# A change to a kernel

A Trainium2 kernel in raw Bass. Each change is traced through the code before it is run; then its result is given, and at the end why.

## The inputs

From the reference program:

~~~python
kernel_name = 'mk_decoder_postln_d1_seqx_r4_0f1b91'
~~~

The reference program's inputs, by name, type and shape:

~~~text
x: float32 [16, 256, 512]
ctx_2048: float32 [16, 256, 512]
L0_attn_Wq: float32 [512, 2048]
L0_attn_bq: float32 [2048]
L0_attn_Wk: float32 [512, 512]
L0_attn_bk: float32 [512]
L0_attn_Wv: float32 [512, 512]
L0_attn_bv: float32 [512]
L0_attn_Wo: float32 [2048, 512]
L0_attn_bo: float32 [512]
L0_xattn_w: float32 [512]
L0_xattn_u: float32 [512]
L0_ffn_W: float32 [512, 512]
L0_ffn_bias: float32 [512]
L0_ffn_rw1: float32 [64, 512]
L0_ffn_rb1: float32 [64]
L0_ffn_rw2: float32 [32, 64]
L0_ffn_rb2: float32 [32]
L0_ffn_A: float32 [16, 16, 512]
L0_ffn_B: float32 [16, 512, 16]
L0_ffn_gates: float32 [16]
~~~

## The kernel

This version passes the check below. Parts that the changes do not touch are left out, as marked.

~~~python
import numpy as np
import concourse.bass as bass
from concourse import mybir
from contextlib import ExitStack
BATCH, T, C = 16, 256, 512
H, HKV, HD = 16, 4, 128
P = 128
KC = C // P
TT = T // P
HALVES = 2
HEADS = H // HALVES
JL = HKV // HALVES
GROUP = H // HKV
SLOTS = 2 * HEADS
TURNS = BATCH // 2
ALL = BATCH * HEADS
EXP, RANK, HID = 16, 16, 64
ER = EXP * RANK // P
EPS = 1e-5
# ... lines 20 to 28 stand in the diff
Q_UNIT = [0, 1, 2, 3, 4, 6, 8, 10]
X_UNIT = {4: 5, 5: 7, 6: 9, 7: 11}
ROPES = HEADS + JL
Q_ROPE = [0, 1, 2, 3, 4, 5, 6, 8]
X_ROPE = {6: 7, 7: 9}
def decoder(nc, xt, xn, ctxt, wq, wk, wv, wo, bq, bk, bv, bo, wdec, ubon, wf, wa, wb, rw1, rw2,
# ... lines 35 to 38 left out
    with ctx:
        def sb(name, shape, dt=fp32):
            return ctx.enter_context(nc.sbuf_tensor(name, shape, dt))
        def sem(name):
            return ctx.enter_context(nc.semaphore(name))
# ... lines 44 to 61 left out
        K = [sb(f"K{i}", [P, 2, JL, T], fr) for i in "hl"]
# ... lines 63 to 67 left out
        RF = sb("RF", [P, 2, T])
        Q = [sb(f"Q{i}", [P, 2, T], fr) for i in "hl"]
# ... lines 70 to 75 left out
        XN = sb("XN", [P, 2, TT, C])
        RO = sb("RO", [P, 2, TT, C])
# ... lines 78 to 81 left out
        PS = sb("PS", [P, KC, T + 1])
        QS = sb("QS", [P, KC, T + 1])
        A2 = sb("A2", [P, KC, T])
        E2 = sb("E2", [P, KC, T])
        AD = sb("AD", [P, KC, T])
        ED = sb("ED", [P, KC, T])
        EV = sb("EV", [P, KC, T])
# ... lines 89 to 102 left out
        X2B = [b[:, :, :].rearrange("p k t -> p (k t)").rearrange("p (a c) -> p a c", a=TT) for b in (AD, ED)]
        WX = QB[:, :, :]
        WT = [a[:, :, :] for a in Q]
# ... lines 106 to 111 left out
        cut = lambda at, n, k: s_flat[:, at:at + n].rearrange("p (a k) -> p a k", k=k)
# ... lines 113 to 117 left out
        bank = [ctx.enter_context(nc.psum_tensor(f"bank{i}", [P, 512], fp32)) for i in range(8)]
        proj_ps = bank[0:2]
        s_ps, pt_ps, ot_ps, tail_ps = bank[2], bank[3], bank[4], bank[7]
        acc_ps = bank[5:7]
        const_in = sem("const_in")
        stage_in = [sem(f"stage_in{i}") for i in range(4)]
        w_hi, w_lo = sem("w_hi"), sem("w_lo")
        consts = sem("consts")
        x_in, x_hi, x_lo = sem("x_in"), sem("x_hi"), sem("x_lo")
        n_in, r_out = ([sem(f"{n}{i}") for i in range(2)] for n in ("n_in", "r_out"))
        n_sum = sem("n_sum")
        projected, evacuated, v_lo = sem("projected"), sem("evacuated"), sem("v_lo")
        swapped = [sem(f"swapped{i}") for i in range(2)]
        rotated, summed = sem("rotated"), sem("summed")
        rope_hi, rope_lo = sem("rope_hi"), sem("rope_lo")
        scored, maxed, exped, inverted, normed = (sem(n) for n in ("scored", "maxed", "exped", "inverted", "normed"))
        turned, pt_hi, pt_lo = sem("turned"), sem("pt_hi"), sem("pt_lo")
        mixed_v, ot_hi, ot_lo, wo_done = sem("mixed_v"), sem("ot_hi"), sem("ot_lo"), sem("wo_done")
        acc_read = sem("acc_read")
        x1_ve, x1_rs, x1_done = sem("x1_ve"), sem("x1_rs"), sem("x1_done")
        x1_turned, kt_copied = sem("x1_turned"), sem("kt_copied")
        v_in = sem("v_in")
# ... lines 140 to 146 stand in the diff
        f_in = [sem(f"f_in{i}") for i in range(2)]
        f_const, fb_in = sem("f_const"), sem("fb_in")
        f_turned, xt_hi, xt_lo, biased, f_ready = (sem(n) for n in ("f_turned", "xt_hi", "xt_lo", "biased", "f_ready"))
        hid_done, hid_exp, hid_1p, hid_inv, silu_done = (sem(n) for n in ("hid_done", "hid_exp", "hid_1p", "hid_inv", "silu_done"))
        low_done, logits_done, lg_b, lg_g, lg_sum = (sem(n) for n in ("low_done", "logits_done", "lg_b", "lg_g", "lg_sum"))
        top_diff, top_exp, top_sum, top_p1, top_p2 = (sem(n) for n in ("top_diff", "top_exp", "top_sum", "top_p1", "top_p2"))
        coef_parts, coef_done, weighted = sem("coef_parts"), sem("coef_done"), sem("weighted")
        wt_turned, wt_hi, wt_lo, f_mm, f_sum = (sem(n) for n in ("wt_turned", "wt_hi", "wt_lo", "f_mm", "f_sum"))
        f_ve, f_rs, f_done = sem("f_ve"), sem("f_rs"), sem("f_done")
        f_out = [sem(f"f_out{i}") for i in range(2)]
        def live(it, n, lag, step=1):
            if (n - lag) % step:
                return False
            return not isinstance(it, int) or 0 <= it * SLOTS + n - lag < ALL
        def head(hf, it, n, lag):
            return it * SLOTS + (hf * ALL + n - lag)
        def batch(hf, it, n, lag):
            return it * 2 + (hf * BATCH + (n - lag) // HEADS)
        def pair(hf, it, n, lag):
            return it + ((hf * BATCH + (n - lag) // HEADS) // 2 + 1)
        def numbered(hf, it, k, per, before, q_order, x_order):
            m, q = k % HEADS, q_order is not None
            if isinstance(it, int) and it * SLOTS + k < 0:
                at = sorted(x_order).index(m)
                return hf * BATCH * per + at, at % 2, (hf * BATCH * per + at) // 2 + 1
            last = isinstance(it, int) and it * 2 + k // HEADS == BATCH - 1
            at = (m if last else q_order[m]) if q else x_order[m]
            at += hf * BATCH * per + (k // HEADS) * per + before
            return it * (2 * per) + at, at % 2, it * per + (at // 2 + 1)
# ... lines 176 to 179 left out
        def rope_q(hf, it, k):
            return numbered(hf, it, k, ROPES, JL, Q_ROPE, None)
        def rope_x(hf, it, k):
            return numbered(hf, it, k, ROPES, JL, None, X_ROPE)
        def above(eng, s, value):
            assert isinstance(value, int) or value.min_val > 0
            if not isinstance(value, int) or value > 0:
                eng.wait_ge(s, value)
        def more(it, n):
            return not isinstance(it, int) or 0 <= it * 2 + n // HEADS + 1 < BATCH
        def extra(it, n):
            m = n % HEADS
            if m < 4 or not more(it, n):
                return None
            par = (n // HEADS + 1) % 2
            return ("V", m - 4, par) if m < 6 else ("K", m - 6, par)
        def run_slots(eng, slot, trailing):
            for hf in range(HALVES):
                peeled = PEELED[hf]
                for n in range(FIRST, peeled * SLOTS):
                    slot(hf, 0, n)
                with eng.Fori(peeled, TURNS - 1) as it:
                    for n in range(SLOTS):
                        slot(hf, it, n)
                for n in range(SLOTS + trailing[hf]):
                    slot(hf, TURNS - 1, n)
# ... lines 206 to 230 left out
        def stage_live(it, n, lag):
            return not isinstance(it, int) or 0 <= it * 2 + n - lag < BATCH
        PIECES = [list(pieces(hf)) for hf in range(HALVES)]
        NP = len(PIECES[0])
        FFN = list(ffn_pieces())
# ... lines 236 to 241 stand in the diff
            for dst, src in CONSTS:
                sp.dma_start(dst[tuple(slice(None) for _ in dst.shape)], src).then_inc(const_in, 16)
            def slot(hf, it, n):
                m = n % HEADS
                if m == 0 and more(it, n):
# ... lines 247 to 249 left out
                if live(it, n, 0):
                    r = rope_q(hf, it, n)[1]
# ... lines 252 to 254 left out
                e = extra(it, n)
                if e and e[0] == "K":
                    r = rope_x(hf, it, n)[1]
# ... lines 258 to 260 left out
                if live(it, n, 4, HEADS):
                    par = ((n - 4) // HEADS) % 2
                    b = batch(0, it, n, 4)
                    above(sp, acc_read, batch(hf, it, n, 4) - 1)
                    sp.dma_start(XN[:, par, :, :], (xn if hf == 0 else resid)[b, :, :].rearrange("(a p) c -> p a c", p=P)).then_inc(n_in[par], 16)
                if hf == 0 and live(it, n, L_TAIL + 1, HEADS):
                    par = ((n - L_TAIL - 1) // HEADS) % 2
# ... lines 268 to 280 stand in the diff
                if hf == 1:
                    sp.wait_ge(wo_done, ALL)
                    for i in range(2):
                        sp.wait_ge(r_out[i], 16 * BATCH // 2)
                for i, (_, src) in enumerate(PIECES[hf]):
# ... lines 286 to 289 left out
                    if i == 0:
                        slot(hf, 0, FIRST)
                peeled = PEELED[hf]
                for n in range(FIRST + 1, peeled * SLOTS):
                    slot(hf, 0, n)
# ... lines 295 to 301 stand in the diff
            sp.dma_start(Fb[:, :], fbias).then_inc(fb_in, 16)
            for i, (_, src) in enumerate(FFN):
                u = 2 * NP + i
                sp.wait_ge(w_lo, u - 3)
                sp.dma_start(stage[:, u % 4, :], src).then_inc(stage_in[u % 4], 16)
            def step(it, n):
                if stage_live(it, n, 0):
                    b = it * 2 + n
                    above(sp, biased, b - 1)
                    sp.dma_start(XN[:, n % 2, :, :], mixed[b, :, :].rearrange("(a p) c -> p a c", p=P)).then_inc(f_in[n % 2], 16)
                if stage_live(it, n, 4):
                    b = it * 2 + (n - 4)
                    sp.wait_ge(f_done, b + 1)
                    sp.dma_start(out[b, :, :].rearrange("(a p) c -> p a c", p=P), RO[:, n % 2, :, :]).then_inc(f_out[n % 2], 16)
# ... lines 316 to 319 left out
        def _(pe):
            def three(dst, lhs, rhs, first=True, last=True):
                nc.tensor.matmul(dst, lhs[0], rhs[0], start=first, stop=False)
                nc.tensor.matmul(dst, lhs[0], rhs[1], start=False, stop=False)
                return nc.tensor.matmul(dst, lhs[1], rhs[0], start=False, stop=last)
            def slot(hf, it, n):
                m = n % HEADS
                if live(it, n, L_S):
                    g, i = head(hf, it, n, L_S), (n - L_S) % SLOTS
                    par, j, q = i // HEADS, (i % HEADS) // GROUP, i % 2
                    pe.wait_ge(rope_lo, rope_q(hf, it, n - L_S)[0] + 1)
                    above(pe, maxed, g)
                    for t, c0, keys in ((0, 0, P), (1, P, T)):
                        last = three(s_ps[:, c0:c0 + keys], [a[:, q, t * P:(t + 1) * P] for a in Q],
                                     [a[:, par, j, 0:keys] for a in K])
                    last.then_inc(scored, 1)
                if live(it, n, 0):
                    u, place, _ = unit_q(hf, it, n)
# ... lines 338 to 341 left out
                    dst = proj_ps[place][:, 0:T]
                    for kc in range(KC):
                        last = three(dst, [w[:, m, kc, :] for w in Wq], [x[:, par, kc, :] for x in X],
                                     kc == 0, kc == KC - 1)
                    last.then_inc(projected, 1)
                e = extra(it, n)
                if e:
                    kind, tile, par = e
                    u, place, _ = unit_x(hf, it, n)
                    dst = proj_ps[place][:, 0:T]
# ... lines 352 to 361 left out
                    for kc in range(KC):
                        if kind == "V":
                            last = three(dst, [x[:, par, kc, tile * P:(tile + 1) * P] for x in X],
                                         [w[:, kc, :] for w in Wv], kc == 0, kc == KC - 1)
                        else:
                            last = three(dst, [w[:, tile, kc, :] for w in Wk],
                                         [x[:, par, kc, :] for x in X], kc == 0, kc == KC - 1)
                    last.then_inc(projected, 1)
# ... lines 370 to 377 stand in the diff
                    above(pe, pt_lo, g)
                    for k in range(3):
                        last = nc.tensor.transpose(pt_ps[:, k * P:(k + 1) * P], S[:, i % 2, k * P:(k + 1) * P], Ident[:, :])
                    last.then_inc(turned, 1)
                if live(it, n, L_PV):
                    g, i = head(hf, it, n, L_PV), (n - L_PV) % SLOTS
                    par, j = i // HEADS, (i % HEADS) // GROUP
                    pe.wait_ge(pt_lo, g + 1)
                    if i % HEADS == 0:
                        pe.wait_ge(v_lo, (batch(hf, it, n, L_PV) + 1) * TT)
                    above(pe, ot_lo, g)
                    vs = [[v[:, par, t, j * HD:(j + 1) * HD] for v in V] for t in range(TT)]
                    three(ot_ps[:, 0:T], vs[0], [a[:, i % 2, 0:T] for a in PT], True, False)
                    three(ot_ps[:, P:T], vs[1], [a[:, i % 2, T:T + P] for a in PT], False, True).then_inc(mixed_v, 1)
# ... lines 392 to 399 stand in the diff
                    pe.wait_ge(ot_lo, g + 1)
                    if isinstance(it, int) and it == 0 and n - L_WO < HEADS:
                        pe.wait_ge(w_lo, hf * NP + TT + JL + HEADS + h + 1)
                    if h == 0:
                        above(pe, acc_read, batch(hf, it, n, L_WO))
                    for t in range(TT):
                        last = three(acc_ps[t][:, :], [a[:, i % 2, t * P:(t + 1) * P] for a in OT],
                                     [w[:, h, :] for w in Wo], h == 0, h == HEADS - 1)
                    last.then_inc(wo_done, 1)
            def turn_x1(hf, it, n, t):
                b = batch(0, it, n, L_TAIL + 2)
                par = ((n - L_TAIL - 2) // HEADS) % 2
# ... lines 412 to 414 left out
                else:
                    pe.wait_ge(kt_copied, TT * b + t)
                for c in range(KC):
# ... lines 418 to 424 stand in the diff
                        pe.wait_ge(kt_copied, TT * min(b + 2, BATCH))
                    else:
                        pe.wait_ge(kt_copied, TT * b + 2 * TT)
                else:
                    pe.wait_ge(x2_sum, TT * b + t)
                for c in range(KC):
# ... lines 431 to 437 stand in the diff
                        b, par = it * 2 + (n - 3), (n - 3) % 2
                        if t == 0:
                            pe.wait_ge(wt_lo, b + 1)
# ... lines 441 to 469 left out
                if stage_live(it, n, 1):
                    b, par = it * 2 + (n - 1), (n - 1) % 2
                    pe.wait_ge(f_in[par], (it + ((n - 1) // 2 + 1)) * 16)
                    for t in range(TT):
                        above(pe, xt_lo, TT * b + (t - 1))
                        for c in range(KC):
                            last = nc.tensor.transpose(bank[t][:, c * P:(c + 1) * P], XN[:, par, t, c * P:(c + 1) * P], Ident[:, :])
# ... lines 477 to 488 left out
        def _(act):
            def copy(dst, src, **kw):
                return nc.scalar.activation(dst, src, ACT.Copy, **kw)
            def evacuate(hf, it, n, unit, rope, bias, kind=None):
                u, place, _ = unit(hf, it, n)
                q = proj_ps[place][:, 0:T]
                act.wait_ge(projected, u + 1)
                if kind is not None:
# ... lines 497 to 499 left out
                    copy(V[0][:, par, tile, :], q).then_inc(evacuated, 1)
                    return
                r, rp, _ = rope(hf, it, n)
                above(act, rotated, r - 1)
                nc.scalar.activation(QB[:, rp, :], q, ACT.Identity, bias=bias).then_inc(evacuated, 1)
            def slot(hf, it, n):
                m = n % HEADS
                if m == 1 and more(it, n):
# ... lines 508 to 511 left out
                    copy(X[0][:, (n // HEADS + 1) % 2, :, :], XR[:, :, :]).then_inc(x_hi, 1)
                if live(it, n, L_S):
                    g, i = head(hf, it, n, L_S), (n - L_S) % 2
# ... lines 515 to 519 left out
                if live(it, n, 0):
                    evacuate(hf, it, n, unit_q, rope_q, Bq[:, hf, m:m + 1])
                e = extra(it, n)
                if e:
# ... lines 524 to 526 left out
                    else:
                        evacuate(hf, it, n, unit_x, rope_x, Bk[:, hf, tile:tile + 1])
                if live(it, n, L_S):
                    g, i = head(hf, it, n, L_S), (n - L_S) % 2
# ... lines 531 to 536 stand in the diff
                    g, i = head(hf, it, n, L_T), (n - L_T) % 2
                    act.wait_ge(turned, g + 1)
                    above(act, mixed_v, g - 1)
                    copy(PT[0][:, i, :], pt_ps[:, 0:P + T]).then_inc(pt_hi, 1)
                if live(it, n, L_PV):
                    g, i = head(hf, it, n, L_PV), (n - L_PV) % SLOTS
                    act.wait_ge(mixed_v, g + 1)
                    above(act, wo_done, g - 1)
# ... lines 545 to 549 left out
            def tail(it, n, part):
                for t in range(TT):
                    if part == t and live(it, n, L_TAIL + 2, HEADS):
                        b = batch(0, it, n, L_TAIL + 2)
# ... lines 554 to 556 left out
                        copy(KT[:, :, t * P:(t + 1) * P], tail_ps[:, :].rearrange("p (c t) -> p c t", c=KC)).then_inc(kt_copied, 1)
                if part == 0 and live(it, n, L_TAIL + 4, HEADS):
                    b = batch(0, it, n, L_TAIL + 4)
                    act.wait_ge(a2_arg, b + 1)
                    nc.scalar.activation(A2[:, :, :], A2[:, :, :], ACT.Exp).then_inc(a2_done, 1)
                if part == 1 and live(it, n, L_TAIL + 4, HEADS):
                    b = batch(0, it, n, L_TAIL + 4)
                    act.wait_ge(e2_arg, b + 1)
                    nc.scalar.activation(E2[:, :, :], E2[:, :, :], ACT.Exp).then_inc(e2_done, 1)
                if part == 0 and live(it, n, L_TAIL + 5, HEADS):
                    b = batch(0, it, n, L_TAIL + 5)
                    act.wait_ge(ed_arg, b + 1)
                    nc.scalar.activation(ED[:, :, :], ED[:, :, :], ACT.Exp).then_inc(ed_done, 1)
                if part == 1 and live(it, n, L_TAIL + 5, HEADS):
                    b = batch(0, it, n, L_TAIL + 5)
                    act.wait_ge(ad_arg, b + 1)
                    nc.scalar.activation(AD[:, :, :], AD[:, :, :], ACT.Exp).then_inc(ad_done, 1)
            act.wait_ge(const_in, 16 * len(CONSTS))
            for hf in range(HALVES):
                def weight(i):
                    u = hf * NP + i
                    act.wait_ge(stage_in[u % 4], 16 * (u // 4 + 1))
                    copy(PIECES[hf][i][0][0], stage[:, u % 4, :]).then_inc(w_hi, 1)
                for i in range(NP):
                    weight(i)
                    if i == TT + JL:
                        slot(hf, 0, FIRST)
                        slot(hf, 0, FIRST + 1)
                peeled = PEELED[hf]
                for n in range(FIRST + 2, peeled * SLOTS):
                    slot(hf, 0, n)
# ... lines 588 to 594 stand in the diff
                    b = it * 2 + (n - 3)
                    act.wait_ge(wt_turned, b + 1)
                    above(act, f_mm, TT * b)
                    copy(WT[0][:, :, :], bank[7][:, :].rearrange("p (r t) -> p r t", r=ER)).then_inc(wt_hi, 1)
                if stage_live(it, n, 2):
                    b, par = it * 2 + (n - 2), (n - 2) % 2
                    above(act, f_mm, TT * (b - 1))
                    for t in range(TT):
                        act.wait_ge(f_turned, TT * b + (t + 1))
                        copy(X[0][:, par, :, t * P:(t + 1) * P], bank[t][:, :].rearrange("p (c t) -> p c t", c=KC)).then_inc(xt_hi, 1)
# ... lines 605 to 611 left out
            for i, ((hi, _), _) in enumerate(FFN):
                u = 2 * NP + i
                act.wait_ge(stage_in[u % 4], 16 * (u // 4 + 1))
                copy(hi, stage[:, u % 4, :]).then_inc(w_hi, 1)
            run_steps(act, step, 3)
        @block.gpsimd
        def _(pool):
            gp = nc.gpsimd
            def rotate(r, rp, nth):
                pool.wait_ge(swapped[rp], nth * 32)
                above(pool, summed, r - 1)
                gp.tensor_tensor(RC[:, rp, :], QB[:, rp, :], Cos[:, :], ALU.mult)
                gp.tensor_tensor(RSN[:, rp, :], SW[:, rp, :], Sin[:, :], ALU.mult).then_inc(rotated, 1)
            def slot(hf, it, n):
                if live(it, n, L_ROPE):
                    rotate(*rope_q(hf, it, n - L_ROPE))
                e = extra(it, n - L_ROPE)
                if e and e[0] == "K":
                    rotate(*rope_x(hf, it, n - L_ROPE))
                if hf == 0 and live(it, n, 8, HEADS):
                    b, par = batch(0, it, n, 8), ((n - 8) // HEADS) % 2
                    pool.wait_ge(n_in[par], pair(0, it, n, 8) * 16)
                    gp.tensor_tensor(XN[:, par, 0, :], XN[:, par, 0, :], Bo[:, :], ALU.add)
                    gp.tensor_tensor(XN[:, par, 1, :], XN[:, par, 1, :], Bo[:, :], ALU.add).then_inc(n_sum, 1)
                if hf == 1:
                    tail(it, n)
            def tail(it, n):
                def at(lag):
                    return live(it, n, L_TAIL + lag, HEADS)
                def bp(lag):
                    return batch(0, it, n, L_TAIL + lag), ((n - L_TAIL - lag) // HEADS) % 2
                if at(0):
                    b, par = bp(0)
                    pool.wait_ge(x1_ve, b + 1)
                    gp.tensor_tensor(RS[:, par, :], VE[:, par, :], Mhalf[:, :], ALU.pow).then_inc(x1_rs, 1)
                if at(4):
                    b, _ = bp(4)
                    pool.wait_ge(mx_done, b + 1)
                    above(pool, qs_done, b)
                    gp.tensor_tensor(E2[:, :, :], KT[:, :, :], MX[:, :, 1:T + 1], ALU.subtract).then_inc(e2_arg, 1)
                if at(5):
                    b, _ = bp(5)
                    pool.wait_ge(e2_done, b + 1)
                    pool.wait_ge(v_in, 16 * b + 16)
                    above(pool, y_turned, TT * b)
# ... lines 657 to 682 stand in the diff
                    pool.wait_ge(f_turned, TT * b + TT)
                    above(pool, f_sum, TT * (b - 1))
                    for t in range(TT):
                        last = gp.tensor_tensor(X2B[par][:, t, :], XN[:, par, t, :], Fb[:, :], ALU.add)
                    last.then_inc(biased, 1)
                if stage_live(it, n, 3):
                    b, par = it * 2 + (n - 3), (n - 3) % 2
                    pool.wait_ge(f_ve, b + 1)
                    gp.tensor_tensor(RS[:, par, :], VE[:, par, :], Mhalf[:, :], ALU.pow).then_inc(f_rs, 1)
            pool.wait_ge(fb_in, 16)
            run_steps(pool, step, 3)
# ... lines 694 to 709 stand in the diff
                if s_live:
                    g, i = head(hf, it, n, L_S), (n - L_S) % 2
                    dve.wait_ge(scored, g + 1)
                    above(dve, turned, g - 1)
                if live(it, n, L_OTL):
                    g, i = head(hf, it, n, L_OTL), (n - L_OTL) % SLOTS
                    j = (i % HEADS) // GROUP
                    dve.wait_ge(ot_hi, g + 1)
                    v.scalar_tensor_tensor(out=OT[1][:, i % 2, :], in0=ot_ps[:, 0:T], scalar=Bv[:, hf, j:j + 1],
                                           in1=OT[0][:, i % 2, :], op0=ALU.add, op1=ALU.subtract).then_inc(ot_lo, 1)
                if s_live:
                    g, i = head(hf, it, n, L_S), (n - L_S) % 2
                    for t, c in ((0, slice(0, P)), (1, slice(P, P + T))):
# ... lines 723 to 728 stand in the diff
                for r, rp, _, dst, used in us:
# ... lines 730 to 736 stand in the diff
                    v.tensor_tensor(X[1][:, par, :, :], XR[:, :, :], X[0][:, par, :, :], ALU.subtract).then_inc(x_lo, 1)
                if s_live:
# ... lines 739 to 748 stand in the diff
                    dve.wait_ge(evacuated, u + 1)
                    v.tensor_tensor(V[1][:, e[2], e[1], :], proj_ps[place][:, 0:T], V[0][:, e[2], e[1], :],
                                    ALU.subtract).then_inc(v_lo, 1)
                for r, rp, _, dst, used in us:
                    dve.wait_ge(rope_hi, r + 1)
                    v.tensor_tensor(dst[1], RF[:, rp, :], dst[0], ALU.subtract).then_inc(rope_lo, 1)
                if hf == 1:
                    tail(it, n, 1)
                if live(it, n, L_T):
# ... lines 758 to 773 stand in the diff
                dve.wait_ge(ready, value)
                for t in range(TT):
                    v.bn_stats(stats[:, par, t, :], RO[:, par, t, :])
                dve.drain()
# ... lines 778 to 780 left out
                v.tensor_scalar(ve[:, par, :], mv[:, par, :, 1], EPS, None, ALU.add).then_inc(done, 1)
            def norm_apply(par, mv, rs, done):
                for t in range(TT):
                    last = v.tensor_scalar(RO[:, par, t, :], RO[:, par, t, :], mv[:, par, t, 0:1], rs[:, par, t:t + 1],
                                           ALU.subtract, ALU.mult)
                last.then_inc(done, 1)
            def tail(it, n, part):
                def at(lag, p):
                    return part == p and live(it, n, L_TAIL + lag, HEADS)
                def bp(lag):
                    return batch(0, it, n, L_TAIL + lag), ((n - L_TAIL - lag) // HEADS) % 2
                if at(0, 2):
                    b, par = bp(0)
                    norm_stats(par, acc_read, BATCH + b + 1, ST, MV, VE, x1_ve)
                if at(1, 1):
                    b, par = bp(1)
                    dve.wait_ge(x1_rs, b + 1)
                    norm_apply(par, MV, RS, x1_done)
                if at(3, 0):
                    b, _ = bp(3)
                    dve.wait_ge(kt_copied, TT * b + TT)
                    above(dve, e2_arg, b)
                    for c in range(KC):
                        last = v.tensor_tensor_scan(MX[:, c, 1:T + 1], Wb[:, c:c + 1].to_broadcast([P, T]), KT[:, c, :], NEG, ALU.add, ALU.max)
                    last.then_inc(mx_done, 1)
                if at(3, 1):
                    b, _ = bp(3)
                    dve.wait_ge(mx_done, b + 1)
                    for c in range(KC):
                        last = v.scalar_tensor_tensor(out=A2[:, c, :], in0=MX[:, c, 0:T], scalar=Wb[:, c:c + 1],
                                                      in1=MX[:, c, 1:T + 1], op0=ALU.add, op1=ALU.subtract)
# ... lines 812 to 818 stand in the diff
                    last.then_inc(d_done, 1)
                if at(4, 1):
                    b, _ = bp(4)
                    dve.wait_ge(d_done, b + 1)
                    v.tensor_scalar(ED[:, :, :], AD[:, :, :], 0.0, None, ALU.min).then_inc(ed_arg, 1)
# ... lines 824 to 876 stand in the diff
            dve.wait_ge(consts, 1)
            for hf in range(HALVES):
                for i in range(NP):
                    u = hf * NP + i
# ... lines 881 to 895 stand in the diff
                    b = it * 2 + (n - 3)
                    dve.wait_ge(wt_hi, b + 1)
                    v.tensor_tensor(WT[1][:, :, :], bank[7][:, :].rearrange("p (r t) -> p r t", r=ER), WT[0][:, :, :], ALU.subtract).then_inc(wt_lo, 1)
# ... lines 899 to 904 left out
                if stage_live(it, n, 2):
# ... lines 906 to 908 left out
                    v.tensor_scalar(HS, HE, 1.0, None, ALU.add).then_inc(hid_1p, 1)
                    dve.wait_ge(hid_1p, b + 1)
                    v.reciprocal(HS, HS).then_inc(hid_inv, 1)
                    dve.wait_ge(hid_inv, b + 1)
                    v.scalar_tensor_tensor(out=HS, in0=bank[2][0:HID, 0:T], scalar=Rb1, in1=HS, op0=ALU.add, op1=ALU.mult).then_inc(silu_done, 1)
                out_sum(it, n, 0)
                if stage_live(it, n, 2):
# ... lines 916 to 918 left out
                    for t in range(TT):
                        last = v.tensor_tensor(LG0[:, t, :], lgp[:, t, :], Rb2, ALU.add)
                    last.then_inc(lg_b, 1)
                    dve.wait_ge(lg_b, b + 1)
                    for t in range(TT):
                        last = v.tensor_tensor(LG[:, t, :], LG0[:, t, :], Gates, ALU.add)
# ... lines 925 to 935 left out
                    v.tensor_scalar(SE, EM, 1.0, None, ALU.add).then_inc(top_sum, 1)
                    dve.wait_ge(top_sum, b + 1)
                    v.reciprocal(P1, SE).then_inc(top_p1, 1)
                    dve.wait_ge(top_p1, b + 1)
                    v.tensor_tensor(P2, EM, P1, ALU.mult).then_inc(top_p2, 1)
                    dve.wait_ge(top_p2, b + 1)
                    dve.wait_ge(lg_sum, b + 1)
                    for t in range(TT):
                        v.tensor_scalar(C1[:, t, :], Iota, I8[:, t, 0:1], P1[:, t, :], ALU.is_equal, ALU.mult)
                        last = v.tensor_scalar(C2[:, t, :], Iota, I8[:, t, 1:2], P2[:, t, :], ALU.is_equal, ALU.mult)
                    last.then_inc(coef_parts, 1)
                    dve.wait_ge(coef_parts, b + 1)
                    v.tensor_tensor(CF, C1, C2, ALU.add).then_inc(coef_done, 1)
# ... lines 949 to 951 left out
                    for t in range(TT):
                        last = v.tensor_tensor(WX[:, t, :].rearrange("p (e r) -> p e r", e=EXP),
                                               bank[3][:, t * T:(t + 1) * T].rearrange("p (e r) -> p e r", e=EXP),
                                               CF[:, t, :].rearrange("p (e r) -> p e r", r=1).to_broadcast([P, EXP, RANK]), ALU.mult)
# ... lines 956 to 963 left out
            def out_sum(it, n, t):
                if stage_live(it, n, 3):
# ... lines 966 to 970 left out
                    v.tensor_tensor(RO[:, par, t, :], bank[5 + t][:, :], X2B[par][:, t, :], ALU.add).then_inc(f_sum, 1)
            for i, ((hi, lo), _) in enumerate(FFN):
# ... lines 973 to 1024 left out
~~~

## The check

Each version is built for the chip and then run in the instruction-level simulator with its race detector on. The run must end, and the outputs must be finite and agree with the reference within bounds. A version can fail by a data race, a semaphore race, a deadlock, NaN or inf, wrong values, a read of memory that it has not written, or a refusal by the build. The simulator fills memory that was never written with NaN and refuses most reads of bytes that still belong to an earlier tile. The race detector takes semaphore waits and drains, with what follows from them, as order. Queue order serves between TensorE's matmuls and transposes, except in the row-tile case below; on another engine it does not order a compute instruction's write after an earlier compute instruction's read, whatever the distance. It also counts as data races, when nothing orders them, two engines on one PSUM bank and 32-partition quadrant, reads included; two matmuls from different row tiles of one tiling mode into one bank and quadrant; and two Pool instructions in which different Q7 cores both read or both write the same 16 partitions, the cores being counted from each operand's start partition. A wait on an engine's compute instruction covers its earlier compute instructions. Most reads of SBUF or PSUM bytes last written under another tensor's name are refused, padding included.

## Change 1, to the kernel above

~~~diff
--- before.py
+++ after.py
@@ -20,9 +20,11 @@
 NEG = -1e38
 MASKED = -3e38
 SCALE = 1.0 / float(np.sqrt(H))
-L_ROPE, L_S, L_T, L_PV, L_WO = 1, 2, 3, 4, 5
-L_OTL = 5
+L_ROPE, L_SUM, L_S, L_T, L_PV, L_WO = 1, 2, 3, 4, 5, 6
+L_OTL = L_WO
+L_Y = 12
 L_TAIL = HEADS - 1 + L_WO + 1
+X_LO = 3
 FIRST = -HEADS
 PEELED = (2, 3, 3)
 UNITS = HEADS + TT + JL
@@ -140,7 +142,8 @@
         mx_done, a2_arg, e2_arg, a2_done, e2_done = (sem(n) for n in ("mx_done", "a2_arg", "e2_arg", "a2_done", "e2_done"))
         d_done, ed_arg, ad_arg, ad_done, ed_done = (sem(n) for n in ("d_done", "ed_arg", "ad_arg", "ad_done", "ed_done"))
         e2v_done, ev_done, qs_done, ps_done = sem("e2v_done"), sem("ev_done"), sem("qs_done"), sem("ps_done")
-        aq_done, den_done, rden_done = sem("aq_done"), sem("den_done"), sem("rden_done")
+        aq_done, den_done, pairs_done, quad_done = (sem(n) for n in ("aq_done", "den_done", "pairs_done", "quad_done"))
+        rquad_done, rden_done, cross_done = sem("rquad_done"), sem("rden_done"), sem("cross_done")
         ap_done, num_done, y_done = sem("ap_done"), sem("num_done"), sem("y_done")
         y_turned, x2_sum, x2_ve, x2_rs, x2_done = (sem(n) for n in ("y_turned", "x2_sum", "x2_ve", "x2_rs", "x2_done"))
         x2_out = [sem(f"x2_out{i}") for i in range(2)]
@@ -236,6 +239,16 @@
         CONSTS = [(Bq, bq), (Bk, bk), (Bv, bv), (Cos, cos_t), (Sin, sin_t), (Mask, mask_t),
                   (Ident, ident_t), (Wb, wdec), (Ub, ubon), (Bo, bo), (Iota, iota_t),
                   (Rb2, rb2), (Gates, gates), (Rw2, rw2), (Rb1, rb1)]
+        def rotations(hf, it, n):
+            found = []
+            k = n - L_SUM
+            if live(it, n, L_SUM):
+                found.append((*rope_q(hf, it, k), [a[:, k % 2, :] for a in Q], head(hf, it, k, 0) - 1))
+            e = extra(it, k)
+            if e and e[0] == "K":
+                found.append((*rope_x(hf, it, k), [a[:, e[2], e[1], :] for a in K],
+                              it * SLOTS + (hf * ALL + k // HEADS * HEADS)))
+            return found
         block = ctx.enter_context(nc.Block())
         @block.sync
         def _(sp):
@@ -268,13 +281,13 @@
                     b = batch(0, it, n, L_TAIL + 1)
                     sp.wait_ge(acc_read, b + 1)
                     sp.dma_start(resid[b, :, :].rearrange("(a p) c -> p a c", p=P), RO[:, par, :, :]).then_inc(r_out[par], 16)
-                if hf == 1 and live(it, n, L_TAIL, HEADS):
-                    b = batch(0, it, n, L_TAIL)
+                if hf == 1 and live(it, n, L_TAIL + 1, HEADS):
+                    b = batch(0, it, n, L_TAIL + 1)
                     above(sp, ev_done, b)
                     sp.dma_start(VT[:, :, :], ctxt[b, :, :, :]).then_inc(v_in, 16)
-                if hf == 1 and live(it, n, L_TAIL + 14, HEADS):
+                if hf == 1 and live(it, n, L_TAIL + 15, HEADS):
                     par = ((n - L_TAIL - 14) // HEADS) % 2
-                    b = batch(0, it, n, L_TAIL + 14)
+                    b = batch(0, it, n, L_TAIL + 15)
                     sp.wait_ge(x2_done, b + 1)
                     sp.dma_start(mixed[b, :, :].rearrange("(a p) c -> p a c", p=P), RO[:, par, :, :]).then_inc(x2_out[par], 16)
             for hf in range(HALVES):
@@ -295,7 +308,7 @@
                 with sp.Fori(peeled, TURNS - 1) as it:
                     for n in range(SLOTS):
                         slot(hf, it, n)
-                for n in range(SLOTS + L_TAIL + 16):
+                for n in range(SLOTS + L_TAIL + 17):
                     slot(hf, TURNS - 1, n)
             for i in range(2):
                 sp.wait_ge(x2_out[i], 16 * BATCH // 2)
@@ -370,8 +383,6 @@
                 if hf == 1:
                     if live(it, n, L_TAIL + 2, HEADS):
                         turn_x1(hf, it, n, 0)
-                    if live(it, n, L_TAIL + 12, HEADS):
-                        turn_y(hf, it, n, 0)
                 if live(it, n, L_T):
                     g, i = head(hf, it, n, L_T), (n - L_T) % SLOTS
                     pe.wait_ge(normed, g + 1)
@@ -392,8 +403,9 @@
                 if hf == 1:
                     if live(it, n, L_TAIL + 2, HEADS):
                         turn_x1(hf, it, n, 1)
-                    if live(it, n, L_TAIL + 12, HEADS):
-                        turn_y(hf, it, n, 1)
+                    for t in range(TT):
+                        if live(it, n, L_TAIL + L_Y + t, HEADS):
+                            turn_y(hf, it, n, t)
                 if live(it, n, L_WO):
                     g, i = head(hf, it, n, L_WO), (n - L_WO) % SLOTS
                     h = i % HEADS
@@ -418,7 +430,7 @@
                     last = nc.tensor.transpose(tail_ps[:, c * P:(c + 1) * P], RO[:, par, t, c * P:(c + 1) * P], Ident[:, :])
                 last.then_inc(x1_turned, 1)
             def turn_y(hf, it, n, t):
-                b = batch(0, it, n, L_TAIL + 12)
+                b = batch(0, it, n, L_TAIL + L_Y + t)
                 pe.wait_ge(y_done, b + 1)
                 if t == 0:
                     if isinstance(it, int):
@@ -431,7 +443,7 @@
                     last = nc.tensor.transpose(tail_ps[:, c * P:(c + 1) * P], EV[:, c, t * P:(t + 1) * P], Ident[:, :])
                 last.then_inc(y_turned, 1)
             pe.wait_ge(const_in, 16 * len(CONSTS))
-            run_slots(pe, slot, (L_TAIL, L_TAIL + 16))
+            run_slots(pe, slot, (L_TAIL, L_TAIL + 17))
             def step(it, n):
                 def dense(t):
                     if stage_live(it, n, 3):
@@ -531,6 +543,10 @@
                     act.wait_ge(inverted, g + 1)
                     copy(S[:, i, 0:P], S[:, i, 0:P], scale=RL[:, i, 0:1])
                     copy(S[:, i, P:P + T], S[:, i, P:P + T], scale=RL[:, i, 1:2]).then_inc(normed, 1)
+                for r, rp, _, dst, used in rotations(hf, it, n):
+                    act.wait_ge(summed, r + 1)
+                    above(act, scored, used)
+                    copy(dst[0], RF[:, rp, :]).then_inc(rope_hi, 1)
                 if hf == 1:
                     tail(it, n, 0)
                 if live(it, n, L_T):
@@ -588,7 +604,7 @@
                 with act.Fori(peeled, TURNS - 1) as it:
                     for n in range(SLOTS):
                         slot(hf, it, n)
-                for n in range(SLOTS + (L_TAIL, L_TAIL + 16)[hf]):
+                for n in range(SLOTS + (L_TAIL, L_TAIL + 17)[hf]):
                     slot(hf, TURNS - 1, n)
             def step(it, n):
                 if stage_live(it, n, 3):
@@ -657,26 +673,38 @@
                     gp.tensor_tensor(EV[:, :, :], E2[:, :, :], VT[:, :, :], ALU.mult).then_inc(e2v_done, 1)
                 if at(6):
                     b, _ = bp(6)
+                    pool.wait_ge(qs_done, b + 1)
+                    pool.wait_ge(ad_done, b + 1)
+                    gp.tensor_tensor(QS[:, :, 0:T], QS[:, :, 0:T], AD[:, :, :], ALU.mult).then_inc(aq_done, 1)
+                if at(7):
+                    b, _ = bp(7)
                     pool.wait_ge(ed_done, b + 1)
                     pool.wait_ge(ps_done, b + 1)
                     gp.tensor_tensor(EV[:, :, :], ED[:, :, :], VT[:, :, :], ALU.mult).then_inc(ev_done, 1)
-                if at(7):
-                    b, _ = bp(7)
-                    pool.wait_ge(ad_done, b + 1)
-                    gp.tensor_tensor(PS[:, :, 0:T], PS[:, :, 0:T], AD[:, :, :], ALU.mult).then_inc(ap_done, 1)
+                    pool.wait_ge(aq_done, b + 1)
+                    gp.tensor_tensor(AD[:, :, :], PS[:, :, 0:T], AD[:, :, :], ALU.mult).then_inc(ap_done, 1)
+                if at(8):
+                    b, _ = bp(8)
                     pool.wait_ge(ap_done, b + 1)
-                    gp.tensor_tensor(EV[:, :, :], EV[:, :, :], PS[:, :, 0:T], ALU.add).then_inc(num_done, 1)
-                if at(12):
-                    b, par = bp(12)
+                    gp.tensor_tensor(EV[:, :, :], EV[:, :, :], AD[:, :, :], ALU.add).then_inc(num_done, 1)
+                if at(9):
+                    b, _ = bp(9)
+                    pool.wait_ge(num_done, b + 1)
+                    pool.wait_ge(den_done, b + 1)
+                    gp.tensor_tensor(EV[:, 0::2, :], EV[:, 0::2, :], A2[:, 1::2, :], ALU.mult)
+                    gp.tensor_tensor(EV[:, 1::2, :], EV[:, 1::2, :], A2[:, 0::2, :], ALU.mult).then_inc(cross_done, 1)
+                if at(L_Y + 2):
+                    b, par = bp(L_Y + 2)
                     pool.wait_ge(x2_ve, b + 1)
                     gp.tensor_tensor(RS2[:, par, :], VE2[:, par, :], Mhalf[:, :], ALU.pow).then_inc(x2_rs, 1)
             pool.wait_ge(const_in, 16 * len(CONSTS))
             gp.tensor_scalar(NRb1, Rb1, -1.0, None, ALU.mult)
             gp.memset(Mhalf[:, :], -0.5)
             gp.memset(MX[:, :, 0:1], NEG)
+            gp.memset(PS[:, :, 0:1], 0.0)
             gp.memset(QS[:, :, 0:1], 0.0).then_inc(consts, 1)
             pool.wait_ge(consts, 1)
-            run_slots(pool, slot, (L_TAIL, L_TAIL + 16))
+            run_slots(pool, slot, (L_TAIL, L_TAIL + 17))
             def step(it, n):
                 if stage_live(it, n, 1):
                     b, par = it * 2 + (n - 1), (n - 1) % 2
@@ -694,16 +722,6 @@
         @block.vector
         def _(dve):
             v = nc.vector
-            def rotations(hf, it, n):
-                found = []
-                k = n - L_ROPE
-                if live(it, n, L_ROPE):
-                    found.append((*rope_q(hf, it, k), [a[:, k % 2, :] for a in Q], head(hf, it, k, 0) - 1))
-                e = extra(it, k)
-                if e and e[0] == "K":
-                    found.append((*rope_x(hf, it, k), [a[:, e[2], e[1], :] for a in K],
-                                  it * SLOTS + (hf * ALL + k // HEADS * HEADS)))
-                return found
             def slot(hf, it, n):
                 m = n % HEADS
                 s_live = live(it, n, L_S)
@@ -723,6 +741,16 @@
                         last = v.tensor_tensor_reduce(out=S[:, i, c], in0=s_ps[:, c], in1=Mask[:, c], scale=-SCALE,
                                                       scalar=3e38, op0=ALU.add, op1=ALU.min, accum_out=NM[:, i, t:t + 1])
                     last.then_inc(maxed, 1)
+                if live(it, n, L_TAIL, HEADS):
+                    b, par = batch(hf, it, n, L_TAIL), ((n - L_TAIL) // HEADS) % 2
+                    dve.wait_ge(wo_done, HEADS * b + HEADS)
+                    dve.wait_ge(n_in[par], pair(hf, it, n, L_TAIL) * 16)
+                    if hf == 0:
+                        dve.wait_ge(n_sum, b + 1)
+                    above(dve, (r_out, x2_out)[hf][par], (pair(0, it, n, L_TAIL) - 1) * 16)
+                    for t in range(TT):
+                        last = v.tensor_tensor(RO[:, par, t, :], acc_ps[t][:, :], XN[:, par, t, :], ALU.add)
+                    last.then_inc(acc_read, 1)
                 if hf == 1:
                     tail(it, n, 0)
                 us = rotations(hf, it, n)
@@ -730,7 +758,7 @@
                     dve.wait_ge(rotated, r + 1)
                     above(dve, rope_lo, r - 1)
                     v.tensor_tensor(RF[:, rp, :], RC[:, rp, :], RSN[:, rp, :], ALU.add).then_inc(summed, 1)
-                if m == 2 and more(it, n):
+                if m == X_LO and more(it, n):
                     nb = it * 2 + (hf * BATCH + n // HEADS + 1)
                     dve.wait_ge(x_hi, nb + 1)
                     par = (n // HEADS + 1) % 2
@@ -739,10 +767,6 @@
                     g, i = head(hf, it, n, L_S), (n - L_S) % 2
                     dve.wait_ge(exped, g + 1)
                     v.reciprocal(RL[:, i, :], L[:, i, :]).then_inc(inverted, 1)
-                for r, rp, _, dst, used in us:
-                    dve.wait_ge(summed, r + 1)
-                    above(dve, scored, used)
-                    v.tensor_copy(dst[0], RF[:, rp, :]).then_inc(rope_hi, 1)
                 e = extra(it, n)
                 if e and e[0] == "V":
                     u, place, _ = unit_x(hf, it, n)
@@ -758,16 +782,6 @@
                     g, i = head(hf, it, n, L_T), (n - L_T) % 2
                     dve.wait_ge(pt_hi, g + 1)
                     v.tensor_tensor(PT[1][:, i, :], pt_ps[:, 0:P + T], PT[0][:, i, :], ALU.subtract).then_inc(pt_lo, 1)
-                if live(it, n, L_TAIL, HEADS):
-                    b, par = batch(hf, it, n, L_TAIL), ((n - L_TAIL) // HEADS) % 2
-                    dve.wait_ge(wo_done, HEADS * b + HEADS)
-                    dve.wait_ge(n_in[par], pair(hf, it, n, L_TAIL) * 16)
-                    if hf == 0:
-                        dve.wait_ge(n_sum, b + 1)
-                    above(dve, (r_out, x2_out)[hf][par], (pair(0, it, n, L_TAIL) - 1) * 16)
-                    for t in range(TT):
-                        last = v.tensor_tensor(RO[:, par, t, :], acc_ps[t][:, :], XN[:, par, t, :], ALU.add)
-                    last.then_inc(acc_read, 1)
                 if hf == 1:
                     tail(it, n, 2)
             def norm_stats(par, ready, value, stats, mv, ve, done):
@@ -812,7 +826,6 @@
                     last.then_inc(a2_arg, 1)
                 if at(4, 0):
                     b, _ = bp(4)
-                    above(dve, ap_done, b)
                     for c in range(KC):
                         last = v.scalar_tensor_tensor(out=AD[:, c, :], in0=KT[:, c, :], scalar=Ub[:, c:c + 1],
                                                       in1=MX[:, c, 0:T], op0=ALU.add, op1=ALU.subtract)
@@ -824,53 +837,62 @@
                 if at(4, 2):
                     b, _ = bp(4)
                     v.tensor_scalar(AD[:, :, :], AD[:, :, :], 0.0, -1.0, ALU.max, ALU.mult).then_inc(ad_arg, 1)
-                if at(5, 0):
+                if at(5, 1):
                     b, _ = bp(5)
                     dve.wait_ge(a2_done, b + 1)
                     dve.wait_ge(e2_done, b + 1)
                     for c in range(KC):
                         last = v.tensor_tensor_scan(QS[:, c, 1:T + 1], A2[:, c, :], E2[:, c, :], 0.0, ALU.mult, ALU.add)
                     last.then_inc(qs_done, 1)
-                if at(5, 2):
-                    b, _ = bp(5)
+                if at(6, 0):
+                    b, _ = bp(6)
                     dve.wait_ge(e2v_done, b + 1)
-                    above(dve, num_done, b)
-                    v.memset(PS[:, :, 0:1], 0.0)
                     for c in range(KC):
                         last = v.tensor_tensor_scan(PS[:, c, 1:T + 1], A2[:, c, :], EV[:, c, :], 0.0, ALU.mult, ALU.add)
                     last.then_inc(ps_done, 1)
-                if at(6, 1):
-                    b, _ = bp(6)
-                    dve.wait_ge(ad_done, b + 1)
-                    dve.wait_ge(qs_done, b + 1)
-                    dve.wait_ge(ps_done, b + 1)
-                    v.tensor_tensor(A2[:, :, :], QS[:, :, 0:T], AD[:, :, :], ALU.mult).then_inc(aq_done, 1)
-                if at(6, 2):
-                    b, _ = bp(6)
+                if at(7, 1):
+                    b, _ = bp(7)
                     dve.wait_ge(aq_done, b + 1)
                     dve.wait_ge(ed_done, b + 1)
-                    v.tensor_tensor(A2[:, :, :], A2[:, :, :], ED[:, :, :], ALU.add).then_inc(den_done, 1)
-                for c, (lag, p) in enumerate(((7, 0), (7, 2), (8, 0), (8, 1))):
-                    if at(lag, p):
-                        b, _ = bp(lag)
-                        if c == 0:
-                            dve.wait_ge(den_done, b + 1)
-                        v.reciprocal(A2[:, c, :], A2[:, c, :]).then_inc(rden_done, 1)
-                if at(9, 1):
+                    dve.wait_ge(ps_done, b + 1)
+                    v.tensor_tensor(A2[:, :, :], QS[:, :, 0:T], ED[:, :, :], ALU.add).then_inc(den_done, 1)
+                if at(8, 0):
+                    b, _ = bp(8)
+                    dve.wait_ge(den_done, b + 1)
+                    dve.wait_ge(ev_done, b + 1)
+                    v.tensor_tensor(ED[:, 0:2, :], A2[:, 0::2, :], A2[:, 1::2, :], ALU.mult).then_inc(pairs_done, 1)
+                if at(8, 1):
+                    b, _ = bp(8)
+                    dve.wait_ge(pairs_done, b + 1)
+                    v.tensor_tensor(ED[:, 2, :], ED[:, 0, :], ED[:, 1, :], ALU.mult).then_inc(quad_done, 1)
+                if at(9, 0):
                     b, _ = bp(9)
-                    dve.wait_ge(rden_done, KC * b + KC)
+                    dve.wait_ge(quad_done, b + 1)
+                    v.reciprocal(ED[:, 3, :], ED[:, 2, :]).then_inc(rquad_done, 1)
+                if at(9, 2):
+                    b, _ = bp(9)
+                    dve.wait_ge(rquad_done, b + 1)
                     dve.wait_ge(num_done, b + 1)
-                    v.tensor_tensor(EV[:, :, :], EV[:, :, :], A2[:, :, :], ALU.mult).then_inc(y_done, 1)
-                for t, p in ((0, 1), (1, 2)):
-                    if at(12, p):
-                        b, par = bp(12)
+                    v.tensor_tensor(AD[:, 0, :], ED[:, 3, :], ED[:, 1, :], ALU.mult)
+                    v.tensor_tensor(AD[:, 1, :], ED[:, 3, :], ED[:, 0, :], ALU.mult).then_inc(rden_done, 1)
+                if at(10, 2):
+                    b, _ = bp(10)
+                    dve.wait_ge(rden_done, b + 1)
+                    dve.wait_ge(cross_done, b + 1)
+                    for c in range(0, KC, 2):
+                        last = v.tensor_tensor(EV[:, c:c + 2, :], EV[:, c:c + 2, :],
+                                               AD[:, c // 2:c // 2 + 1, :].to_broadcast([P, 2, T]), ALU.mult)
+                    last.then_inc(y_done, 1)
+                for t in range(TT):
+                    if at(L_Y + 1 + t, 0):
+                        b, par = bp(L_Y + 1 + t)
                         dve.wait_ge(y_turned, TT * b + t + 1)
                         v.tensor_tensor(RO[:, par, t, :], tail_ps[:, :], RO[:, par, t, :], ALU.add).then_inc(x2_sum, 1)
-                if at(12, 2):
-                    b, par = bp(12)
+                if at(L_Y + 2, 1):
+                    b, par = bp(L_Y + 2)
                     norm_stats(par, x2_sum, TT * b + TT, ST2, MV2, VE2, x2_ve)
-                if at(13, 1):
-                    b, par = bp(13)
+                if at(L_Y + 3, 0):
+                    b, par = bp(L_Y + 3)
                     dve.wait_ge(x2_rs, b + 1)
                     norm_apply(par, MV2, RS2, x2_done)
             dve.wait_ge(const_in, 16 * len(CONSTS))
@@ -881,15 +903,15 @@
                     dve.wait_ge(w_hi, u + 1)
                     v.tensor_tensor(PIECES[hf][i][0][1], stage[:, u % 4, :], PIECES[hf][i][0][0], ALU.subtract).then_inc(w_lo, 1)
                     if i == TT + JL:
-                        for n in range(FIRST, FIRST + 3):
+                        for n in range(FIRST, FIRST + X_LO + 1):
                             slot(hf, 0, n)
                 peeled = PEELED[hf]
-                for n in range(FIRST + 3, peeled * SLOTS):
+                for n in range(FIRST + X_LO + 1, peeled * SLOTS):
                     slot(hf, 0, n)
                 with dve.Fori(peeled, TURNS - 1) as it:
                     for n in range(SLOTS):
                         slot(hf, it, n)
-                for n in range(SLOTS + (L_TAIL + 1, L_TAIL + 16)[hf]):
+                for n in range(SLOTS + (L_TAIL + 1, L_TAIL + 17)[hf]):
                     slot(hf, TURNS - 1, n)
             def step(it, n):
                 if stage_live(it, n, 3):
~~~

### Trace

1. Hunks in order.
   - Constants: L_SUM=2, L_S=3, L_T=4, L_PV=5, L_WO=L_OTL=6, L_Y=12, L_TAIL=14 (was 13), X_LO=3.
   - Semaphores: adds pairs_done, quad_done, rquad_done, cross_done.
   - `rotations` becomes shared, with lag L_SUM.
   - SP: VT load at lag 1 after L_TAIL, `mixed` store at lag 15, 17 trailing slots.
   - PE: turn_y split over lags 12 and 13, placed before L_WO.
   - ACT: takes the rope hi copy into Q[0]/K[0].
   - Pool: aq in QS, ap in AD, num, a cross multiply into EV, one memset of PS column 0.
   - DVE: acc_read moved earlier in the slot; tail rebuilt with one reciprocal over a product of four denominators; startup runs four slots.

2. SP store: `par = ((n - L_TAIL - 14) // HEADS) % 2` with lag 15. Does the stale 14 pick the wrong half? At n = 14+15+8k it gives (1+8k)//8 = k, the same parity as 15 would give. Closed by the arithmetic. Trailing: the last batch of turn 7 stores at n = 8+29 = 37, and the range ends at 16+31 = 47.

3. Symbolic loop values: hf 1 enters Fori at it=3, or 48 slots; the largest lag is 29. hf 0 enters at 32, largest lag 15. For `above(act, scored, used)`, n=0 gives k=-2, and it=2 gives 32-2-1 = 29 for Q and 32-8 = 24 for K, both positive. At n=-8, k=-10 has m=6, but `more(0,-10)` tests 0 <= -1, so no rotation is invented.

4. Rope pipeline. Slots 6 and 7 carry ropes 6,7 and 8,9. Pool slot 8 rotates 8 and 9 under `above(pool, summed, r - 1)`, needing 7 and then 8 sums; DVE slot 8 sums ropes 6 and 7. DVE there needs `rotated` 7 and 8 (Pool slot 7) and `rope_lo` 5 and 6 (DVE slots 6 and 7). ACT slot 8 evacuates rope 10 after `rotated` 9, Pool slot 8. Can this circle? DVE issues the sums before `dve.wait_ge(exped, g + 1)`, and its earlier waits in that slot need PE's L_S, whose rope_lo came from DVE slot 7. No cycle.

5. ACT's new block waits `summed`, then `scored`. DVE waits `rope_hi` only after its inverted block, and ACT's block stands after the inverted wait, so neither waits backwards. Reuse of Q[k%2]: scored >= g-1 means head g-2 is finished; PE does that at slot n-1. K of batch b+1 needs scored >= 8b, all of batch b-1; its last score is slot 8b+2 and the write is slot 8b+8. RF is overwritten after rope_lo r-1, which follows ACT's read through rope_hi.

6. V: the last PV of batch b-1 is now PE slot 8b+4, the slot in which V of batch b+1 is evacuated. The guard lines in `evacuate` are left out. If ACT waits there for that mixed_v, PE still reaches it: its transposes and PV matmuls need normed from slot 8b+3, pt_lo from 8b+3, and ot_lo of head 8b-2, which DVE makes early in slot 8b+4 from ot_hi of 8b+3. No deadlock by these lines.

7. X_LO=3: x_hi is at m=1, V projections start at m=4. DVE startup runs -8 to -5, and -5 % 8 = 3, so the lo part is produced before DVE continues to the later weights.

8. acc_read: slot 8b+14 waits wo_done 8b+8, produced by PE slot 8b+13 from ot_lo of DVE slot 8b+13. PE's next h=0 waits acc_read at the end of slot 8b+14. RO[par] of b+2 needs x2_out; x2_done is lag 15 part 0 and the new write lag 16.

9. turn_y. t=0 at lag 12 needs y_done (lag 10 part 2) and kt_copied through b+1 (lag 10). t=1 at lag 13 waits x2_sum 2b+1, made by DVE at lag 13 part 0 from y_turned of slot 12. Pool's next e2v, lag 5 of b+1 = lag 13 of b, waits y_turned 2b+2 in that same slot; PE and DVE need no Pool tail from it. Then norm statistics are lag 14 part 1, pow Pool lag 14, apply lag 15.

10. QS and PS. aq multiplies QS columns 0..255 in place; column 0 stays 0 times a finite exponential. den waits aq_done; the next scan follows `den_done`, waited at (8,0). ap no longer writes PS, so PS column 0 keeps its zero from Pool's memset, and `pool.wait_ge(consts, 1)` covers it. The removed `num_done` wait before the PS scan: e2v_done of b+1 comes from Pool after ap of b, so a wait on it covers the read.

11. AD: DVE's `above(dve, ap_done, b)` is gone. Users since are Pool num (lag 8), DVE rden (9,2) and y (10,2); the new write is lag 12. num is covered by `dve.wait_ge(num_done, b + 1)` at (9,2). The y read is on DVE itself, where queue order alone would not do. At lag 11, `dve.wait_ge(mx_done, b + 1)` of the next batch waits on a DVE instruction issued after y, so it covers y. Within Pool, ap overwrites AD after `pool.wait_ge(aq_done, b + 1)`.

12. ED: pairs overwrites ED[0:2] after den_done and ev_done, the two readers. The next ED write at lag 12 also lies behind mx_done. A2: den waits ps_done, hence both scans; Pool cross reads A2, and y waits cross_done before lag 11 rewrites A2. EV: ev waits ps_done, num waits ap_done (later on Pool than ev), cross waits num_done and den_done. The two cross operations touch disjoint chunks and start at the same partition.

13. VT: loaded at lag 1 of b+1, lag 9 of b, after ev_done (lag 7); Pool needs it at lag 5.

14. Arithmetic: ED[0]=A0A1, ED[1]=A2A3, ED[3]=1/(A0A1A2A3). AD[0]=1/(A0A1), AD[1]=1/(A2A3). EV0·A1·AD[0] = EV0/A0, and the other chunks follow alike. Is the product safe? One of AD, ED is 1 at each element, and the running sum scaled by its maximum is at least 1 where AD is 1, so each denominator lies between 1 and about 257; the product is at most about 4.4e9. At t=0 the huge difference gives AD=0, ED=1.

15. Operands: ACT copies SBUF to SBUF; Pool has no PSUM operand, as the Trainium skill's PSUM page requires. The middle-axis broadcast is of a size-1 dimension. tail_ps is handed between PE and DVE by y_turned and x2_sum. No buffer is added.

16. One existing place: (4,1) reads AD and (4,2) writes it, with no printed wait that plainly covers the read. The change leaves both as they were, so nothing is newly exposed, but the order is not shown.

17. Forecast: every followed chain closes. The riskiest new access is DVE's AD rewrite without the ap_done wait, closed by `num_done` at (9,2) and `mx_done` at lag 11. Residual doubt lies in the unseen V and tail_ps guards. A pass is expected.

Verdict before the run: it passes the check (chance of passing: 82 in 100).

### Result

The version passed the check.

## Why change 1 passed

A near version deadlocked:

~~~text
DeadlockException: Deadlock detected!
simulate(): machine quiescent with 30 timeline(s) still parked — deadlock:
  core 0 I-11514: parked on SemWait { wait: SyncWait { sync_type: semaphore, id: 126, ant_name: Some("maxed"), wait_mode: sem_ge_imm, wait_value: Some(153), wait_reg: None }, receive_overhead_ns: 8 }
  core 0 I-13722: parked on SemWait { wait: SyncWait { sync_type: semaphore, id: 168, ant_name: Some("y_turned"), wait_mode: sem_ge_imm, wait_value: Some(2), wait_reg: None }, receive_overhead_ns: 35 }
[cut]
~~~

From that version to this one:

~~~diff
--- before.py
+++ after.py
@@ -384,6 +384,4 @@
                     if live(it, n, L_TAIL + 2, HEADS):
                         turn_x1(hf, it, n, 0)
-                    if live(it, n, L_TAIL + L_Y, HEADS):
-                        turn_y(hf, it, n, 0)
                 if live(it, n, L_T):
                     g, i = head(hf, it, n, L_T), (n - L_T) % SLOTS
@@ -406,6 +404,7 @@
                     if live(it, n, L_TAIL + 2, HEADS):
                         turn_x1(hf, it, n, 1)
-                    if live(it, n, L_TAIL + L_Y, HEADS):
-                        turn_y(hf, it, n, 1)
+                    for t in range(TT):
+                        if live(it, n, L_TAIL + L_Y + t, HEADS):
+                            turn_y(hf, it, n, t)
                 if live(it, n, L_WO):
                     g, i = head(hf, it, n, L_WO), (n - L_WO) % SLOTS
@@ -432,5 +431,5 @@
                 last.then_inc(x1_turned, 1)
             def turn_y(hf, it, n, t):
-                b = batch(0, it, n, L_TAIL + L_Y)
+                b = batch(0, it, n, L_TAIL + L_Y + t)
                 pe.wait_ge(y_done, b + 1)
                 if t == 0:
@@ -885,7 +884,7 @@
                                                AD[:, c // 2:c // 2 + 1, :].to_broadcast([P, 2, T]), ALU.mult)
                     last.then_inc(y_done, 1)
-                for t, p in ((0, 0), (1, 1)):
-                    if at(L_Y + 1, p):
-                        b, par = bp(L_Y + 1)
+                for t in range(TT):
+                    if at(L_Y + 1 + t, 0):
+                        b, par = bp(L_Y + 1 + t)
                         dve.wait_ge(y_turned, TT * b + t + 1)
                         v.tensor_tensor(RO[:, par, t, :], tail_ps[:, :], RO[:, par, t, :], ALU.add).then_inc(x2_sum, 1)
~~~

The place most likely to break is `turn_y` with t=1, because PE's `pe.wait_ge(x2_sum, TT * b + t)` needs DVE's addition of t=0.

In the near version both turns ran at lag 12, while DVE added t=0 at lag 13. For batch 0 of the second half, PE would wait for `x2_sum` 1 in slot 14+12 = 26, and DVE would produce it in slot 27. There DVE first runs `dve.wait_ge(scored, g + 1)` with g = 128+24 = 152. PE scores that head only at the start of slot 27, so the two form a cycle.

The parked `maxed` 153 is g+1 for this head, likely ACT's wait. The parked `y_turned` 2 is likely Pool's `above(pool, y_turned, TT * b)` at lag 5 of batch 1, slot 14+5+8 = 27. DVE's own wait for that value would follow `x2_sum` 1. The PE and DVE rows are not in the printed part of the message.

The passing line is `if live(it, n, L_TAIL + L_Y + t, HEADS)`. It puts t=1 in slot 27, behind that slot's scores, so DVE can finish t=0 first. The rule comes from the code: on an in-order engine, a wait must not stand before the instruction that its own producer needs.

The trace in hindsight. The forecast was right. Step 9 decided it: it pairs the t=1 wait on `x2_sum` 2b+1 with DVE's lag 13 part 0. It leaves out that DVE waits for `scored` first, and that PE's scores stand ahead of `turn_y` in that slot; that order is what the near version broke. Step 4's rope numbers are each two too low: `rope_q` passes `JL`, which is 2, as `before`, for the two K ropes made at startup, so slots 6 and 7 carry ropes 8, 9 and 10, 11, and the waits there shift by two alike; its order and its conclusion stand. 

Step 6 rested on left-out guards for V, and step 17 names them with those of `tail_ps`; the run met no deadlock or reported race there. Step 16 left the read of `AD` at (4,1) before its write at (4,2) open. The run reported no race there, but no printed line shows why, and the pass settles nothing about the chip.

To carry over. When work is moved between slots of a software pipeline, check for each wait on another engine that those of the producer's earlier waits which depend on the waiting engine, directly or through a third engine, are met by instructions that stand before that wait on the waiting engine.
